# A change to a kernel

A Trainium2 kernel in raw Bass. Each change is traced through the code before it is run; then its result is given, and at the end why.

## The inputs

From the reference program:

~~~python
kernel_name = 'mk_decoder_postln_d1_seqx_r2_754a04'
~~~

The reference program's inputs, by name, type and shape:

~~~text
x: float32 [4, 2048, 512]
ctx_1024: float32 [4, 154, 512]
fside_1x16xSxS2_0: float32 [1, 16, 2048, 154]
L0_attn_Wq: float32 [512, 512]
L0_attn_Wk: float32 [512, 512]
L0_attn_fc1_w: float32 [16, 1]
L0_attn_fc1_b: float32 [16]
L0_attn_fc2_w: float32 [512, 16]
L0_attn_fc2_b: float32 [512]
L0_xattn_w_out: float32 [512, 512]
L0_ffn_W_in: float32 [512, 2048]
L0_ffn_b_in: float32 [2048]
L0_ffn_W_out: float32 [2048, 512]
L0_ffn_b_out: float32 [512]
~~~

## The kernel

This version passes the check below. Parts that the changes do not touch are left out, as marked.

~~~python
# ... lines 1 to 6 stand in the diff
BF16 = mybir.dt.bfloat16
ALU = mybir.AluOpType
ACT = mybir.ActivationFunctionType
AX = mybir.AxisListType
RMAX = bass.bass_isa.ReduceOp.max
P = 128
BATCH, SEQ, DIM = 4, 2048, 512
KEYS = 154
HEADS = 16
HD = DIM // HEADS
INNER = 16
FF = 2048
KC = DIM // P
BLK = 512
EPS = 1e-5
FC2_ROWS = 6 * (INNER + 1)
KPAD = 160
KTAIL = 32
# ... lines 25 to 32 stand in the diff
    YSCALE = 2.0 ** -8
    ZMAX = 5e17
    OVERFLOW = float(np.finfo(np.float32).max) * YSCALE ** 2
    JOBS = 2 * KC
    BF16_MAX = (2.0 - 2.0 ** -7) * 2.0 ** 127
    with ExitStack() as ctx:
# ... lines 39 to 49 stand in the diff
        fc1_wb = sb("fc1_wb", [P, INNER + 1], F32)
        fc1_bb = sb("fc1_bb", [P, INNER + 1], F32)
        fc2_f = sb("fc2_f", [FC2_ROWS, DIM], F32)
        fc2_part = sb("fc2_part", [FC2_ROWS, DIM], BF16)
        fc2_sum = sb("fc2_sum", [FC2_ROWS, DIM], F32)
# ... lines 55 to 65 stand in the diff
        part = sb("part", [P, 2, 4, 2], F32)
        o_sum = sb("o_sum", [P, 4], F32)
        pre = sb("pre", [P, 4, INNER + 1], F32)
        h_parts = sb("h_parts", [P, 4, FC2_ROWS], BF16)
        hT = sb("hT", [FC2_ROWS, BLK], BF16)
# ... lines 71 to 78 left out
        kb_stage = sb("kb_stage", [P, 4 * KEYS], F32)
# ... lines 80 to 89 left out
        consts_in = sem("consts_in")
        tables_in = sem("tables_in")
        x1_out = [sem(f"x1_out{i}") for i in range(2)]
        keys_in = sem("keys_in")
        ks_out = sem("ks_out")
        kb_out = sem("kb_out")
# ... lines 96 to 104 left out
        proj_done = sem("proj_done")
        raw_ready = sem("raw_ready")
        rope_products = sem("rope_products")
        rope_half = sem("rope_half")
        rope_ready = sem("rope_ready")
        scores_ready = sem("scores_ready")
        exp_done = sem("exp_done")
# ... lines 112 to 114 left out
        hT_ready = sem("hT_ready")
        a_ready = sem("a_ready")
        xs_ready = sem("xs_ready")
        y_ready = sem("y_ready")
# ... lines 119 to 128 left out
        PIECES = [(i, k0, min(1024, (i + 1) * P - k0)) for i in range(SEQ // P) for k0 in range(0, (i + 1) * P, 1024)]
        NPIECE = len(PIECES)
# ... lines 131 to 133 left out
        NBLOCKS = BATCH * BLOCKS
        def at(b, j, off):
            return b + (j + off) // BLOCKS, (j + off) % BLOCKS
        def inside(b, j):
            return not isinstance(b, int) or 0 <= b * BLOCKS + j < NBLOCKS
        def counts(value):
            return not isinstance(value, int) or value > 0
        def over_steps(eng, step):
            step(-1, BLOCKS - 1)
            for j in range(BLOCKS):
                step(0, j)
            with eng.Fori(1, BATCH - 1) as b:
                for j in range(BLOCKS):
                    step(b, j)
            for j in range(BLOCKS):
# ... lines 149 to 155 stand in the diff
            sp.dma_start(xc[:, 0], x_cols[0, :, 0:BLK].rearrange("(c p) t -> p c t", p=P)).then_inc(xc_in[0], 16)
            sp.dma_start(w_stage[:, 1], wq_cols.rearrange("(c p) o -> p c o", p=P)).then_inc(weights_in[1], 16)
            sp.dma_start(xc[:, 1], x_cols[0, :, BLK:2 * BLK].rearrange("(c p) t -> p c t", p=P)).then_inc(xc_in[1], 16)
            def step(b, j):
                if inside(*at(b, j, 2)) and not (isinstance(b, int) and b < 0):
                    nb, nj = at(b, j, 2)
                    sp.wait_ge(x_lo_ready, b * BLOCKS + j + 1)
                    sp.dma_start(xc[:, nj % 2], x_cols[bass.ds(nb, 1), :, nj * BLK:(nj + 1) * BLK].rearrange(
                        "b (c p) t -> p (b c) t", p=P)).then_inc(xc_in[nj % 2], 16)
                if inside(b, j):
                    n = b * BLOCKS + j if isinstance(b, int) else sp.snap(b * BLOCKS + j)
# ... lines 167 to 172 left out
        def _(pool):
            pool.memset(minus_half[:], -0.5).then_inc(consts_set, 1)
            pool.dma_start(ident_f[:], identity).then_inc(consts_in, 16)
            pool.dma_start(cos_sb[:], rope_cos.rearrange("(c p) t -> p c t", p=P)).then_inc(tables_in, 16)
            pool.dma_start(sin_sb[:], rope_sin.rearrange("(c p) t -> p c t", p=P)).then_inc(tables_in, 16)
            pool.dma_start(mask_sb[:], causal_bias).then_inc(consts_in, 16)
            pool.dma_start(fc2_f[:], fc2_stack).then_inc(consts_in, 16)
            pool.dma_start(fc2_pick[:], fc2_select).then_inc(consts_in, 16)
            pool.wait_ge(consts_set, 3)
            pool.dma_start(fc1_wb[:, 0:INNER], fc1_w.rearrange("d a -> a d").to_broadcast([P, INNER])).then_inc(consts_in, 16)
            pool.dma_start(fc1_bb[:, 0:INNER], fc1_b.rearrange("(a d) -> a d", a=1).to_broadcast([P, INNER])).then_inc(consts_in, 16)
            def root_and_store(b, j):
# ... lines 185 to 188 left out
                pool.tensor_tensor(stats[:, 3, :], var[:], minus_half[:], ALU.pow).then_inc(rstd_ready, 1)
                pool.wait_ge(x1_ready, 4 * (n + 1))
                pool.dma_start(x1_rows[bass.ds(b, 1), j * BLK:(j + 1) * BLK, :].rearrange("b (t p) d -> p (b t) d", p=P),
                               x1[:, j % 2]).then_inc(x1_out[j % 2], 16)
# ... lines 193 to 199 left out
            def split_keys(b, j):
# ... lines 201 to 204 left out
                if counts(n):
                    pool.wait_ge(ks_out, 16 * n)
                    pool.wait_ge(kb_out, 16 * n)
# ... lines 208 to 214 left out
                pool.dma_start(ks_dram[bass.ds(b, 1), :, j * 4 * KPAD:(j + 1) * 4 * KPAD].rearrange(
                    "b r k -> r (b k)"), ks16[:]).then_inc(ks_out, 16)
                pool.dma_start(kb_dram[bass.ds(b, 1), :, j * 4 * KEYS:(j + 1) * 4 * KEYS].rearrange(
                    "b r k -> r (b k)"), kb16[:]).then_inc(kb_out, 16)
                load_keys(*at(b, j, 1))
            def step(b, j):
                if isinstance(b, int) and b < 0:
# ... lines 222 to 232 stand in the diff
                if not inside(b, j):
                    return
                n = b * BLOCKS + j
                act.wait_ge(proj_done, n * JOBS + job + 1)
                if job % KC == 0 and counts(n * 2 + job // KC):
                    act.wait_ge(rope_ready, n * 2 + job // KC - 1)
                act.activation(raw[:, job // KC, job % KC, :], ps_proj[job % 2][:], ACT.Copy,
                               scale=1.0 / WSCALE).then_inc(raw_ready, 1)
            def exps(b, j, lo, hi):
                if not inside(b, j):
                    return
                for s in [s for s, piece in enumerate(PIECES) if piece[0] // 4 == j][lo:hi]:
                    i, k0, w = PIECES[s]
                    act.wait_ge(scores_ready, b * NPIECE + s + 1)
                    if i % 4 == 0 and k0 == 0 and counts(b * BLOCKS + j - 1):
                        act.wait_ge(o_ready, b * BLOCKS + j - 1)
                    if counts(b * NPIECE + s - 1):
                        act.wait_ge(exp_done, b * NPIECE + s - 1)
                    act.activation(exp_out[:, s % 2, 0:w], ps_s[s % 2][:, 0:w], ACT.Exp, scale=SCORE_SCALE,
                                   accum_out=part[:, j % 2, i % 4, k0 // 1024:k0 // 1024 + 1]).then_inc(exp_done, 1)
            def attn_relu(b, j):
                if not inside(b, j):
                    return
                n = b * BLOCKS + j
                act.wait_ge(pre_T, n + 1)
                if counts(n):
                    act.wait_ge(a_ready, 4 * n)
                act.activation(hT[:, :], ps_h16[0:FC2_ROWS, 0:BLK], ACT.Copy).then_inc(hT_ready, 1)
            def squares(b, j, t):
                if not inside(b, j):
                    return
                n = b * BLOCKS + j
                act.wait_ge(z_ready, 4 * n + t + 1)
                if counts(4 * n + t):
                    act.wait_ge(sq_ready, 4 * n + t)
                if t == 0 and counts(n):
                    act.wait_ge(var_ready, n)
                act.activation(sq_out[:], y[:, j % 2, t, :], ACT.Square,
                               accum_out=stats[:, 2, t:t + 1]).then_inc(sq_ready, 1)
            def scale_rows(b, j):
                if not inside(b, j):
                    return
                n = b * BLOCKS + j
                act.wait_ge(xr_in[j % 2], 16 * (b * 2 + j // 2 + 1))
                if counts(n):
                    act.wait_ge(y_ready, 4 * n)
                act.activation(xs[:], xr[:, j % 2], ACT.Copy, scale=YSCALE).then_inc(xs_ready, 1)
# ... lines 280 to 294 stand in the diff
            dve.memset(fc1_wb[:], 0.0).then_inc(consts_set, 1)
            dve.memset(fc1_bb[:], 1.0).then_inc(consts_set, 1)
# ... lines 297 to 304 left out
            def split(b, j):
# ... lines 306 to 308 left out
                if counts(n - 1):
                    dve.wait_ge(proj_done, (n - 1) * JOBS)
                dve.wait_ge(xc_in[j % 2], 16 * (b * 2 + j // 2 + 1))
                dve.tensor_copy(x_hi[:, j % 2], xc[:, j % 2]).then_inc(x_hi_ready, 1)
                dve.wait_ge(x_hi_ready, n + 1)
                dve.tensor_tensor(x_lo[:, j % 2], xc[:, j % 2], x_hi[:, j % 2], ALU.subtract).then_inc(x_lo_ready, 1)
            def rope_parts(b, j, m):
# ... lines 316 to 320 left out
                dve.wait_ge(raw_ready, n * JOBS + KC * (m + 1))
                if isinstance(n, int) and n == 0:
                    dve.wait_ge(tables_in, 32)
                if counts(2 * n + m):
                    dve.wait_ge(rope_ready, 2 * n + m)
                for q, (a, t) in enumerate(((x_1, cos_b), (x_2, sin_b), (x_2, cos_b), (x_1, sin_b))):
                    dve.tensor_tensor(rope_t[:, q], a, t, ALU.mult).then_inc(rope_products, 1)
            def rope_sums(b, j, m):
# ... lines 329 to 331 left out
                if m == 0:
                    dst = kT[:, :, j * BLK:(j + 1) * BLK]
                    if counts(b * NPIECE):
                        dve.wait_ge(scores_ready, b * NPIECE)
                else:
                    dst = qT[:, j % 2]
                    before, jb = at(b, j, -2)
                    if inside(before, jb):
                        dve.wait_ge(scores_ready, before * NPIECE + done_after[jb])
                dve.wait_ge(rope_products, 4 * r + 2)
                dve.tensor_tensor(dst[:, 0:2, :], rope_t[:, 0], rope_t[:, 1], ALU.subtract).then_inc(rope_half, 1)
                dve.wait_ge(rope_products, 4 * r + 4)
                dve.wait_ge(rope_half, r + 1)
                dve.tensor_tensor(dst[:, 2:4, :], rope_t[:, 2], rope_t[:, 3], ALU.add).then_inc(rope_ready, 1)
            def first_layer(b, j):
# ... lines 347 to 349 left out
                dve.wait_ge(exp_done, b * NPIECE + done_after[j])
# ... lines 351 to 376 left out
            def residual(b, j):
                if not inside(b, j):
                    return
                n = b * BLOCKS + j
                dve.wait_ge(xs_ready, n + 1)
                if counts(n):
                    dve.wait_ge(x1_ready, 4 * n)
                for t in range(4):
                    dve.wait_ge(a_ready, 4 * n + t + 1)
                    dve.scalar_tensor_tensor(out=y[:, j % 2, t, :], in0=ps_a[:], scalar=1.0,
                                             in1=xs[:, t, :], op0=ALU.mult, op1=ALU.add,
                                             accum_out=stats[:, 0, t:t + 1]).then_inc(y_ready, 1)
                    dve.wait_ge(y_ready, 4 * n + t + 1)
                    dve.tensor_scalar(stats[:, 1, t:t + 1], stats[:, 0, t:t + 1], -1.0 / DIM, None,
                                      ALU.mult).then_inc(mean_ready, 1)
                    dve.wait_ge(mean_ready, 4 * n + t + 1)
                    dve.tensor_scalar(y[:, j % 2, t, :], y[:, j % 2, t, :], stats[:, 1, t:t + 1], ZMAX,
                                      ALU.add, ALU.min).then_inc(z_half, 1)
                    dve.wait_ge(z_half, 4 * n + t + 1)
                    dve.tensor_scalar(y[:, j % 2, t, :], y[:, j % 2, t, :], -ZMAX, None,
                                      ALU.max).then_inc(z_ready, 1)
# ... lines 398 to 410 left out
            def normalise(b, j):
# ... lines 412 to 418 left out
                if counts(16 * (b * 2 + j // 2)):
                    dve.wait_ge(x1_out[j % 2], 16 * (b * 2 + j // 2))
# ... lines 421 to 426 left out
            dve.wait_ge(consts_in, 6 * 16)
# ... lines 428 to 442 left out
                dve.scalar_tensor_tensor(out=fc2_sb[:], in0=fc2_f[:], scalar=fc2_pick[:, 2:3], in1=fc2_sum[:],
                                         op0=ALU.mult, op1=ALU.add).then_inc(operands_ready, 1)
# ... lines 445 to 453 stand in the diff
                normalise(*at(b, j, -1))
                first_layer(b, j)
# ... lines 456 to 458 left out
        @block.tensor
        def _(pe):
            def project(b, j, m, o):
                if not inside(b, j):
                    return
                n = b * BLOCKS + j
                job = m * KC + o
# ... lines 466 to 469 left out
                if counts(n * JOBS + job - 1):
                    pe.wait_ge(raw_ready, n * JOBS + job - 1)
                terms = [(w, x_, c) for w, x_ in ((w_hi, x_hi), (w_lo, x_hi), (w_hi, x_lo)) for c in range(KC)]
                for s, (w, x_, c) in enumerate(terms):
# ... lines 474 to 486 stand in the diff
                        wh = min(BLK, w - h)
                        out = ps_s[s % 2][:, h:h + wh]
                        for c in range(KC):
                            if c == KC - 1 and k0 + h + wh == (i + 1) * P:
                                pe.matmul(ps_s[s % 2][:, h + wh - P:h + wh], ident_bf[:], mask_sb[:],
                                          start=False, stop=False)
                            mm = pe.matmul(out, qT[:, j % 2, c, (i % 4) * P:(i % 4 + 1) * P],
                                           kT[:, c, k0 + h:k0 + h + wh], start=(c == 0), stop=(c == KC - 1))
                    mm.then_inc(scores_ready, 1)
            def transpose_pre(b, j):
                if not inside(b, j):
                    return
                n = b * BLOCKS + j
                pe.wait_ge(pre_step, 9 * (n + 1))
                if counts(n):
                    pe.wait_ge(hT_ready, n)
                for t in range(4):
                    mm = pe.transpose(ps_h16[0:FC2_ROWS, t * P:(t + 1) * P], h_parts[:, t, :], ident_bf[:])
                mm.then_inc(pre_T, 1)
            def second_layer(b, j, t):
                if not inside(b, j):
                    return
                n = b * BLOCKS + j
                pe.wait_ge(hT_ready, n + 1)
                if isinstance(n, int) and n == 0 and t == 0:
                    pe.wait_ge(operands_ready, 9)
                if counts(4 * n + t):
                    pe.wait_ge(y_ready, 4 * n + t)
                pe.matmul(ps_a[:], hT[:, t * P:(t + 1) * P], fc2_sb[:], start=True, stop=True).then_inc(a_ready, 1)
# ... lines 516 to 533 stand in the diff
        def sb(name, shape, dt):
            return ctx.enter_context(nc.sbuf_tensor(name, shape, dt))
        def sem(name):
            return ctx.enter_context(nc.semaphore(name))
        def pair(name):
# ... lines 539 to 559 stand in the diff
        comb = sb("comb", [P, 2, 2, P], F32)
        comb_hi = sb("comb_hi", [P, 2, 2, P], F16)
        comb_lo = sb("comb_lo", [P, 2, 2, P], F16)
        combT = sb("combT", [P, 2, 2, KC, BLK], F16)
# ... lines 564 to 574 left out
        ps_m = [ctx.enter_context(nc.psum_tensor(f"ps_m{i}", [P, 512], F32)) for i in range(2)]
        ps_l = [ctx.enter_context(nc.psum_tensor(f"ps_l{i}", [P, 512], F32)) for i in range(2)]
        ps_o = [ctx.enter_context(nc.psum_tensor(f"ps_o{i}", [P, 512], F32)) for i in range(2)]
# ... lines 578 to 584 stand in the diff
        wo_in = sem("wo_in")
        half_set = sem("half_set")
# ... lines 587 to 592 left out
        bt_in = [sem(f"bt_in{g}") for g in range(GROUPS)]
# ... lines 594 to 602 left out
        exp_done = sem("exp_done2")
# ... lines 604 to 612 left out
        y_ready = sem("y_ready2")
        bn_ready = sem("bn_ready")
        mv_ready = sem("mv_ready")
        vare_ready = sem("vare_ready")
        rstd_ready = sem("rstd_ready2")
# ... lines 618 to 624 stand in the diff
        def inside(n, i):
            return not isinstance(n, int) or 0 <= 4 * n + i < QUARTERS
# ... lines 627 to 647 left out
        def first(n):
            return isinstance(n, int) and n == 0
# ... lines 650 to 652 left out
        def _(sp):
# ... lines 654 to 673 left out
                                       stack[:, t % 2].rearrange("p h d -> p (h d)")).then_inc(st_in[t % 2], 16)
            def load_x1(s, b, t):
# ... lines 676 to 681 stand in the diff
                sp.dma_start(x1t[:, t % 2], x1_rows[b].rearrange("(s t p) d -> s t p d", t=4, p=P)[
                    bass.ds(s, 1), t].rearrange("s p d -> p (s d)")).then_inc(x1_in[t % 2], 16)
            def load_residual(s, b, t):
# ... lines 685 to 687 left out
                if not (isinstance(s, int) and tile < 2):
                    sp.wait_ge(y_ready, tile - 1)
                sp.dma_start(xres[:, t % 2], x1_rows[b].rearrange("(n p) d -> n p d", p=P)[
                    bass.ds(4 * s + t, 1)].rearrange("n p d -> p (n d)")).then_inc(xres_in[t % 2], 16)
            def load_bias(s, g):
                sp.dma_start(bt_main[:, g], bias_main[4 * g:4 * g + 4].rearrange("h k (s t) -> k h s t", t=BLK)[
                    :, :, bass.ds(s, 1), :].rearrange("k h s t -> k h (s t)")).then_inc(bt_in[g], 16)
                sp.dma_start(bt_tail[:, g], bias_tail[g].rearrange("k (s t) -> k s t", t=BLK)[
                    :, bass.ds(s, 1), :].rearrange("k s t -> k (s t)")).then_inc(bt_in[g], 16)
            def load_kb(b, e):
                sp.dma_start(kb[:, e], kb_dram[b]).then_inc(kb_in[e], 16)
            def load_ks(b, e):
                rows = ks_dram[b].rearrange("r (h k) -> r h k", h=HEADS)
                sp.dma_start(ks[0:3 * HD, e], rows[0:3 * HD]).then_inc(ks_in[e], 16)
                sp.dma_start(ks[3 * HD:STACK, e], rows[3 * HD:STACK]).then_inc(ks_in[e], 16)
# ... lines 703 to 726 stand in the diff
                load_residual(*span_at(s, b, i, -6))
                if isinstance(s, int) and n == 0 and i < 2:
                    load_bias(0, 2 + i)
                if isinstance(s, int) and n == 0 and i == 2:
                    w_chunks = w_out.rearrange("(c p) n -> p c n", p=P)
# ... lines 732 to 735 left out
                if i == 0 and not (isinstance(s, int) and n >= UNITS - 2):
                    sp.wait_ge(mx_done, 32 * (n + 1))
                    load_kb((b + 2) % BATCH, b % 2)
# ... lines 739 to 752 left out
        def _(pool):
            pool.memset(minus_half[:], -0.5).then_inc(half_set, 1)
            def load_rows(s, t):
                pool.dma_start(b_rows[:, t], bias_rows.rearrange("h (s t p) k -> t p h s k", t=4, p=P)[
                    t, :, :, bass.ds(s, 1), :].rearrange("p h s k -> p h (s k)")).then_inc(rows_in[t], 16)
# ... lines 758 to 782 left out
            def finish(s, b, t):
# ... lines 784 to 791 left out
                pool.tensor_tensor(spacer[:], minus_half[:], minus_half[:], ALU.mult)
                pool.tensor_scalar(x2t[:, e], y[:, e], mv[:, e, 0:1], rstd[:, e:e + 1],
                                   ALU.subtract, ALU.mult).then_inc(x2_ready, 1)
# ... lines 795 to 802 stand in the diff
                combined_low(*span_at(s, b, i, -2))
                reciprocal_root(*span_at(s, b, i, -7))
                finish(*span_at(s, b, i, -7))
                low_half(*span_at(s, b, i, 6))
                if isinstance(s, int) and not 0 <= n < 4 * (UNITS // BATCH - 1):
                    pass
                elif b == 2:
                    pool.wait_ge(mx_done, 8 * (4 * (n + 1) + i + 1))
                    load_rows(s + 1, i)
            over_spans(pool, quarter)
            pool.wait_ge(amax_set, QUARTERS + 1)
            pool.dma_start(amax_x, amax_run[:]).then_inc(amax_out, 16)
# ... lines 815 to 818 left out
        def _(act):
# ... lines 820 to 837 left out
            def weights(n, g, k):
# ... lines 839 to 844 left out
                act.activation(pT[:, g % 2, k, :], logit[:, (g + k) % 4], ACT.Exp, scale=SCALE).then_inc(exp_done, 1)
# ... lines 846 to 872 left out
        @block.vector
        def _(dve):
            def maximum(nu, t, k):
# ... lines 876 to 881 left out
                dve.tensor_reduce(stack[:, t % 2, 2 * k:2 * k + 2, 3 * HD], ps_m[k % 2][:, 0:2 * KEYS].rearrange(
                    "p (h k) -> p h k", h=2), AX.X, ALU.max, negate=True).then_inc(mx_ready, 1)
            def add_bias(n, g, k):
                if not inside(n, g):
# ... lines 886 to 891 stand in the diff
                    dve.wait_ge(exp_done, at - 3)
                bias = bt_tail[:, g] if k == 0 else bt_main[:, g, k - 1]
                dve.tensor_tensor(logit[:, (g + k) % 4], ps_l[(5 * g + k) % 2][:], bias, ALU.add).then_inc(biased, 1)
            def normalise(nu, g, c):
# ... lines 896 to 898 left out
                o = ps_o[c][:, 0:8 * VW].rearrange("p (a w) -> p a w", w=VW)
# ... lines 900 to 909 left out
            def residual(nu, t):
                if not inside(nu, t):
                    return
                tile = 4 * nu + t
                s = t % 2
                dve.wait_ge(w_done, tile + 1)
                dve.wait_ge(xres_in[s], 16 * (2 * nu + t // 2 + 1))
                if not (isinstance(tile, int) and tile < 2):
                    dve.wait_ge(x2_ready, tile - 1)
                dve.scalar_tensor_tensor(out=y[:, s], in0=ps_w[:], scalar=1.0 / WSCALE, in1=xres[:, s],
                                         op0=ALU.mult, op1=ALU.add).then_inc(y_ready, 1)
                dve.wait_ge(y_ready, tile + 1)
                dve.bn_stats(bn[:, s], y[:, s]).then_inc(bn_ready, 1)
                dve.wait_ge(bn_ready, tile + 1)
                dve.memset(bn_spacer[:], 0.0)
                dve.bn_aggr(mv[:, s], bn[:, s]).then_inc(mv_ready, 1)
                dve.wait_ge(mv_ready, tile + 1)
                if not (isinstance(tile, int) and tile < 2):
                    dve.wait_ge(rstd_ready, tile - 1)
                dve.tensor_scalar(vare[:, s:s + 1], mv[:, s, 1:2], EPS, None, ALU.add).then_inc(vare_ready, 1)
            dve.wait_ge(consts_in, 16)
# ... lines 931 to 980 left out
        def _(pe):
            def max_pair(nu, t, eu, k):
# ... lines 983 to 985 left out
                if k == 0:
                    pe.wait_ge(qT_in[t % 2], 16 * (2 * nu + t // 2 + 1))
                    pe.wait_ge(kb_in[eu], 16 * (nu // 2 + 1))
                    pe.wait_ge(rows_in[t], 16 * (nu // 4 + 1))
                if not (isinstance(tile, int) and 8 * tile + k < 2):
                    pe.wait_ge(mx_ready, 8 * tile + k - 1)
                out = ps_m[k % 2][:, 0:2 * KEYS]
                pe.matmul(out, q_heads[:, t % 2, (k // 2) * P:(k // 2 + 1) * P],
                          kb[:, eu, 2 * k * KEYS:(2 * k + 2) * KEYS], start=True, stop=False)
                pe.matmul(out, ident_h[:], b_rows[:, t, 2 * k:2 * k + 2, :],
                          start=False, stop=True).then_inc(mx_done, 1)
            def logits(n, e, g, k):
# ... lines 998 to 1003 stand in the diff
                    pe.wait_ge(ks_in[e], 32 * (n // 2 + 1))
                if not (isinstance(at, int) and at < 2):
# ... lines 1006 to 1015 left out
            def values(nu, g, eu, t, part):
# ... lines 1017 to 1020 left out
                if part == 0 and t % 2 == 0:
                    pe.wait_ge(exp_done, 5 * (4 * nu + g + 1))
# ... lines 1023 to 1048 left out
            def project(nu, t, eu, c):
# ... lines 1050 to 1052 left out
                if c == 0:
                    pe.wait_ge(ct_ready, 4 * (nu + 1))
                    if first(tile):
                        pe.wait_ge(wo_ready, 4)
                    if not first(tile):
                        pe.wait_ge(y_ready, tile)
                for a, w in ((0, wo_hi), (1, wo_hi), (0, wo_lo)):
                    mm = pe.matmul(ps_w[:], combT[:, eu, a, c, t * P:(t + 1) * P], w[:, c, :],
                                   start=(c == 0 and a == 0 and w is wo_hi), stop=(c == KC - 1 and w is wo_lo))
# ... lines 1062 to 1069 stand in the diff
                for k in range(8):
                    max_pair(*at(n, i, 5), (e + (i + 5) // 4) % 2, k)
# ... lines 1072 to 1080 left out
def feed_forward_stage(nc, x2_rows, amax_x, w_in_rows, b_in, w_out_rows, b_out, identity, hidden, resid, out):
    NBLK = BATCH * SEQ // BLK
# ... lines 1083 to 1088 left out
    with ExitStack() as outer:
        def keep(name, shape, dt):
            return outer.enter_context(nc.sbuf_tensor(name, shape, dt))
# ... lines 1092 to 1097 left out
        hT_in = [outer.enter_context(nc.semaphore(f"hT_in{g}")) for g in range(FG)]
        with ExitStack() as ctx:
            def sb(name, shape, dt):
                return ctx.enter_context(nc.sbuf_tensor(name, shape, dt))
            def sem(name):
                return ctx.enter_context(nc.semaphore(name))
# ... lines 1104 to 1123 left out
            x_hi = sb("x_hi3", [P, 2, 4, DIM], F16)
            x_lo = sb("x_lo3", [P, 2, 4, DIM], F16)
# ... lines 1126 to 1131 left out
            consts_in = sem("consts_in3")
# ... lines 1133 to 1159 left out
            block = ctx.enter_context(nc.Block())
            @block.sync
            def _(sp):
# ... lines 1163 to 1169 left out
                sp.dma_start(ident_f[:], identity).then_inc(consts_in, 16)
                sp.dma_start(ax[:], amax_x).then_inc(ax_in, 16)
                sp.dma_start(b_in_sb[:], b_in).then_inc(consts_in, 16)
# ... lines 1173 to 1239 left out
            def _(act):
# ... lines 1241 to 1248 left out
                act.wait_ge(consts_in, 32)
# ... lines 1250 to 1272 left out
            def _(dve):
                dve.memset(amax_run[:], 0.0).then_inc(h_run, 1)
                dve.wait_ge(consts_in, 32)
# ... lines 1276 to 1303 left out
                def split(n, e):
# ... lines 1305 to 1315 left out
                    dve.tensor_scalar(x_hi[:, e], x_int[:], ROUND, None, ALU.subtract).then_inc(x_hi_ready, 1)
# ... lines 1317 to 1419 left out
        with ExitStack() as ctx:
            def sb(name, shape, dt):
                return ctx.enter_context(nc.sbuf_tensor(name, shape, dt))
            def sem(name):
                return ctx.enter_context(nc.semaphore(name))
# ... lines 1425 to 1428 left out
            minus_half = sb("minus_half4", [P, 1], F32)
# ... lines 1430 to 1451 left out
            y_ready = sem("y_ready4")
# ... lines 1453 to 1458 left out
            block = ctx.enter_context(nc.Block())
            @block.sync
            def _(sp):
# ... lines 1462 to 1466 left out
                def load_row(n, t):
                    if not (isinstance(n, int) and n == 0 and t < 2):
                        sp.wait_ge(y_ready, 4 * n + t - 1)
# ... lines 1470 to 1481 left out
            def _(pool):
                pool.memset(minus_half[:], -0.5).then_inc(half_set, 1)
                pool.wait_ge(half_set, 1)
                def root(n, t):
                    s = t % 2
                    pool.wait_ge(vare_ready, 4 * n + t + 1)
                    pool.tensor_tensor(rstd[:, s:s + 1], vare[:, s:s + 1], minus_half[:], ALU.pow).then_inc(rstd_ready, 1)
# ... lines 1489 to 1534 left out
            def _(dve):
# ... lines 1536 to 1561 left out
                def residual(n, t):
                    tile = 4 * n + t
                    s = t % 2
                    dve.wait_ge(o_done, tile + 1)
                    dve.wait_ge(xrb_in[s], 16 * (2 * n + t // 2 + 1))
                    if not (isinstance(n, int) and tile < 2):
                        dve.wait_ge(out_ready, tile - 1)
                    dve.scalar_tensor_tensor(out=y[:, s], in0=ps[t][:], scalar=o_scale[:], in1=xrb[:, s],
                                             op0=ALU.mult, op1=ALU.add).then_inc(y_ready, 1)
                    dve.wait_ge(y_ready, tile + 1)
                    dve.bn_stats(bn[:, s], y[:, s]).then_inc(bn_ready, 1)
                    dve.wait_ge(bn_ready, tile + 1)
                    dve.memset(bn_spacer[:], 0.0)
                    dve.bn_aggr(mv[:, s], bn[:, s]).then_inc(mv_ready, 1)
                    dve.wait_ge(mv_ready, tile + 1)
                    dve.tensor_scalar(vare[:, s:s + 1], mv[:, s, 1:2], EPS, None, ALU.add).then_inc(vare_ready, 1)
# ... lines 1578 to 1606 left out
            def _(pe):
                def blk(n, e):
                    for t in range(4):
                        if not (isinstance(n, int) and n == 0):
                            pe.wait_ge(y_ready, 4 * n + t - 3)
# ... lines 1612 to 1625 left out
def build(nc, x_rows, x_cols, wq_cols, wk_cols, fc1_w, fc1_b, fc2_stack, fc2_select, rope_cos, rope_sin, causal_bias,
          identity, key_stack, key_blocks, v_main, v_tail, bias_rows, bias_main, bias_tail, w_out,
          w_in_rows, b_in, w_out_rows, b_out, out):
    x1_rows = nc.dram_tensor("x1_rows", (BATCH, SEQ, DIM), F32).ap()
    x2_rows = nc.dram_tensor("x2_rows", (BATCH, SEQ, DIM), F32).ap()
    ks_dram = nc.dram_tensor("ks_dram", (BATCH, STACK, HEADS * KPAD), F16).ap()
    kb_dram = nc.dram_tensor("kb_dram", (BATCH, P, HEADS * KEYS), F16).ap()
# ... lines 1633 to 1642 stand in the diff
    angle = inv_freq[:, None] * np.arange(SEQ, dtype=np.float32)[None, :]
    return np.cos(angle).astype(np.dtype("bfloat16")), np.sin(angle).astype(np.dtype("bfloat16"))
def host_arrays(**inputs):
# ... lines 1646 to 1649 left out
    ctxk = arr["ctx_1024"].reshape(BATCH, KEYS, HEADS, HD)
    by_dim = ctxk.transpose(0, 3, 2, 1)
    key_stack = np.zeros((BATCH, STACK, HEADS, KPAD), np.float32)
    for r in range(3):
        key_stack[:, r * HD:(r + 1) * HD, :, :KEYS] = by_dim
    key_stack[:, 3 * HD, :, :KEYS] = 1.0
    key_blocks = np.zeros((BATCH, 4, HD, GROUPS, 4, KEYS), np.float32)
    v_main = np.ones((BATCH, P, HEADS, VW), np.float32)
    v_main[:, :, :, :HD] = ctxk[:, :P]
    v_tail = np.zeros((BATCH, 4, KTAIL, GROUPS, 4, VW), np.float32)
    bias_tail = np.full((GROUPS, 4, KTAIL, SEQ), -1e30, np.float32)
# ... lines 1661 to 1666 left out
    out = dict(
        key_stack=key_stack.reshape(BATCH, STACK, HEADS * KPAD),
        key_blocks=key_blocks.reshape(BATCH, P, HEADS * KEYS),
        v_main=v_main,
        v_tail=v_tail.reshape(BATCH, P, GROUPS, 4 * VW),
        bias_rows=bias,
        bias_main=bias[:, :, :P].transpose(0, 2, 1),
        bias_tail=bias_tail.reshape(GROUPS, P, SEQ),
        w_out=arr["L0_xattn_w_out"],
# ... lines 1676 to 1679 left out
        x_rows=arr["x"],
        x_cols=arr["x"].transpose(0, 2, 1),
        wq_cols=arr["L0_attn_Wq"].T,
        wk_cols=arr["L0_attn_Wk"].T,
        fc1_w=arr["L0_attn_fc1_w"],
        fc1_b=arr["L0_attn_fc1_b"],
        fc2_stack=np.tile(np.concatenate([arr["L0_attn_fc2_w"].T, arr["L0_attn_fc2_b"][None]]), (6, 1)),
        fc2_select=np.repeat(np.eye(3, dtype=np.float32)[[0, 1, 2, 0, 1, 0]], INNER + 1, axis=0),
        rope_cos=cos,
        rope_sin=sin,
        causal_bias=np.where(k > q, np.float32(-1e30), np.float32(0.0)).astype(np.dtype("bfloat16")),
        identity=np.eye(P, dtype=np.float32),
# ... lines 1692 to 1707 left out
~~~

## The check

Each version is built for the chip and then run in the instruction-level simulator with its race detector on. The run must end, and the outputs must be finite and agree with the reference within bounds. A version can fail by a data race, a semaphore race, a deadlock, NaN or inf, wrong values, a read of memory that it has not written, or a refusal by the build. The simulator fills memory that was never written with NaN and refuses most reads of bytes that still belong to an earlier tile. The race detector takes semaphore waits and drains, with what follows from them, as order. Queue order serves between TensorE's matmuls and transposes, except in the row-tile case below; on another engine it does not order a compute instruction's write after an earlier compute instruction's read, whatever the distance. It also counts as data races, when nothing orders them, two engines on one PSUM bank and 32-partition quadrant, reads included; two matmuls from different row tiles of one tiling mode into one bank and quadrant; and two Pool instructions in which different Q7 cores both read or both write the same 16 partitions, the cores being counted from each operand's start partition. A wait on an engine's compute instruction covers its earlier compute instructions. Most reads of SBUF or PSUM bytes last written under another tensor's name are refused, padding included.

## Change 1, to the kernel above

~~~diff
--- before.py
+++ after.py
@@ -1,6 +1,7 @@
 import numpy as np
 import concourse.bass as bass
 from concourse import mybir
+from collections import namedtuple
 from contextlib import ExitStack
 F32 = mybir.dt.float32
 F16 = mybir.dt.float16
@@ -25,8 +26,11 @@
 GROUPS = HEADS // 4
 VW = HD + 1
 STACK = 3 * HD + 1
+SelfAttentionDone = namedtuple("SelfAttentionDone", "x1_out ks_out kb_out proj_done raw_ready rope_ready exp_done "
+                               "hT_ready y_ready scores_ready a_ready blocks jobs pieces")
 def self_attention_stage(nc, x_rows, x_cols, wq_cols, wk_cols, fc1_w, fc1_b, fc2_stack, fc2_select,
-                         rope_cos, rope_sin, causal_bias, identity, key_stack, key_blocks, ks_dram, kb_dram, x1_rows):
+                         rope_cos, rope_sin, causal_bias, identity, key_stack, key_blocks, ks_dram, kb_dram, x1_rows, bias_rows, b_rows, rows_in,
+                         block, sems):
     BLOCKS = SEQ // BLK
     SCORE_SCALE = float(DIM) ** -0.5
     WSCALE = 64.0
@@ -39,11 +43,16 @@
         def sb(name, shape, dt):
             return ctx.enter_context(nc.sbuf_tensor(name, shape, dt))
         def sem(name):
-            return ctx.enter_context(nc.semaphore(name))
+            return sems.enter_context(nc.semaphore(name))
         w_hi = sb("w_hi", [P, 2, KC, DIM], F16)
         w_lo = sb("w_lo", [P, 2, KC, DIM], F16)
         cos_sb = sb("cos_sb", [P, 2, SEQ], BF16)
         sin_sb = sb("sin_sb", [P, 2, SEQ], BF16)
+        xc = sb("xc", [P, 2, KC, BLK], F32)
+        x_hi = sb("x_hi", [P, 2, KC, BLK], F16)
+        x_lo = sb("x_lo", [P, 2, KC, BLK], F16)
+        raw = sb("raw", [P, 2, KC, BLK], BF16)
+        rope_t = sb("rope_t", [P, 4, 2, BLK], BF16)
         mask_sb = sb("mask_sb", [P, P], BF16)
         ident_bf = sb("ident_bf", [P, P], BF16)
         ident_f = sb("ident_f", [P, P], F32)
@@ -55,11 +64,6 @@
         fc2_pick = sb("fc2_pick", [FC2_ROWS, 3], F32)
         fc2_sb = sb("fc2_sb", [FC2_ROWS, DIM], BF16)
         minus_half = sb("minus_half", [P, 4], F32)
-        xc = sb("xc", [P, 2, KC, BLK], F32)
-        x_hi = sb("x_hi", [P, 2, KC, BLK], F16)
-        x_lo = sb("x_lo", [P, 2, KC, BLK], F16)
-        raw = sb("raw", [P, 2, KC, BLK], BF16)
-        rope_t = sb("rope_t", [P, 4, 2, BLK], BF16)
         kT = sb("kT", [P, KC, SEQ], BF16)
         qT = sb("qT", [P, 2, KC, BLK], BF16)
         exp_out = sb("exp_out", [P, 2, 1024], BF16)
@@ -149,7 +153,6 @@
                 step(BATCH - 1, j)
             step(BATCH, 0)
         x_row_blocks = x_rows.rearrange("b (j t p) d -> (b j) p t d", t=4, p=P)
-        block = ctx.enter_context(nc.Block())
         @block.sync
         def _(sp):
             sp.dma_start(w_stage[:, 0], wk_cols.rearrange("(c p) o -> p c o", p=P)).then_inc(weights_in[0], 16)
@@ -222,11 +225,10 @@
                     load_keys(0, 0)
                 root_and_store(*at(b, j, -1))
                 split_keys(b, j)
+                if isinstance(b, int) and b == BATCH - 1:
+                    pool.dma_start(b_rows[:, j], bias_rows[:, j * P:(j + 1) * P, :].rearrange("h p k -> p h k")).then_inc(
+                        rows_in[j], 16)
             over_steps(pool, step)
-            for s in range(2):
-                pool.wait_ge(x1_out[s], 16 * NBLOCKS // 2)
-            pool.wait_ge(ks_out, 16 * NBLOCKS)
-            pool.wait_ge(kb_out, 16 * NBLOCKS)
         @block.scalar
         def _(act):
             def evacuate(b, j, job):
@@ -280,15 +282,18 @@
             def step(b, j):
                 for o in range(KC):
                     evacuate(*at(b, j, 1), o)
-                    if o > 0:
-                        squares(*at(b, j, -1), o - 1)
-                exps(b, j, 0, 2)
+                    if o == 0:
+                        attn_relu(*at(b, j, -1))
+                    if o > 1:
+                        squares(*at(b, j, -1), o - 2)
+                exps(b, j, 0, 1)
+                squares(*at(b, j, -1), 2)
+                exps(b, j, 1, 3)
                 squares(*at(b, j, -1), 3)
-                exps(b, j, 2, NPIECE)
+                exps(b, j, 3, NPIECE)
                 for o in range(KC):
                     evacuate(*at(b, j, 1), KC + o)
                 scale_rows(b, j)
-                attn_relu(b, j)
             over_steps(act, step)
         @block.vector
         def _(dve):
@@ -445,9 +450,9 @@
             def step(b, j):
                 if isinstance(b, int) and b == 0 and j == 0:
                     split_second_layer()
-                residual(*at(b, j, -1))
                 if inside(*at(b, j, 2)) and not (isinstance(b, int) and b < 0 and j < BLOCKS - 1):
                     split(*at(b, j, 2))
+                residual(*at(b, j, -1))
                 rope_parts(*at(b, j, 1), 0)
                 variance(*at(b, j, -1))
                 rope_sums(*at(b, j, 1), 0)
@@ -474,13 +479,12 @@
                     mm = pe.matmul(ps_proj[job % 2][:], w[:, m, c, o * P:(o + 1) * P], x_[:, j % 2, c, :],
                                    start=(s == 0), stop=(s == len(terms) - 1))
                 mm.then_inc(proj_done, 1)
-            def scores(b, j):
-                if not inside(b, j):
-                    return
-                pe.wait_ge(rope_ready, 2 * (b * BLOCKS + j + 1))
-                for s, (i, k0, w) in enumerate(PIECES):
-                    if i // 4 != j:
-                        continue
+            def scores(b, j, lo, hi):
+                if not inside(b, j):
+                    return
+                if lo == 0:
+                    pe.wait_ge(rope_ready, 2 * (b * BLOCKS + j + 1))
+                for s, (i, k0, w) in [(s, piece) for s, piece in enumerate(PIECES) if piece[0] // 4 == j][lo:hi]:
                     if counts(b * NPIECE + s - 1):
                         pe.wait_ge(exp_done, b * NPIECE + s - 1)
                     for h in range(0, w, BLK):
@@ -516,18 +520,27 @@
             def step(b, j):
                 for o in range(KC):
                     project(*at(b, j, 1), 0, o)
-                    second_layer(*at(b, j, -1), o)
+                    if o == 0:
+                        transpose_pre(*at(b, j, -1))
+                    else:
+                        second_layer(*at(b, j, -1), o - 1)
                 if isinstance(b, int) and b * BLOCKS + j == 0:
                     pe.wait_ge(consts_in, 6 * 16)
                     pe.wait_ge(operands_ready, 1)
-                scores(b, j)
+                scores(b, j, 0, 1)
+                second_layer(*at(b, j, -1), 3)
+                scores(b, j, 1, NPIECE)
                 for o in range(KC):
                     project(*at(b, j, 1), 1, o)
-                transpose_pre(b, j)
             over_steps(pe, step)
+    return SelfAttentionDone(x1_out=x1_out, ks_out=ks_out, kb_out=kb_out, proj_done=proj_done, raw_ready=raw_ready,
+                             rope_ready=rope_ready, exp_done=exp_done, hT_ready=hT_ready, y_ready=y_ready,
+                             scores_ready=scores_ready, a_ready=a_ready, blocks=NBLOCKS, jobs=NBLOCKS * JOBS,
+                             pieces=BATCH * NPIECE)
 def cross_attention_stage(nc, x1_rows, ks_dram, kb_dram, v_main, v_tail, bias_rows, bias_main, bias_tail,
-                          w_out, identity, x2_rows, amax_x):
+                          w_out, identity, x2_rows, amax_x, b_rows, rows_in, block, done):
     UNITS = BATCH * SEQ // BLK
+    BLOCKS = SEQ // BLK
     SCALE = float(HD) ** -0.5
     WSCALE = 64.0
     with ExitStack() as ctx:
@@ -539,21 +552,20 @@
             return [sem(f"{name}{i}") for i in range(2)]
         ident_f = sb("ident_f2", [P, P], F32)
         ident_h = sb("ident_h", [P, P], F16)
-        wo_hi = sb("wo_hi", [P, KC, DIM], F16)
-        wo_lo = sb("wo_lo", [P, KC, DIM], F16)
-        minus_half = sb("minus_half2", [P, 1], F32)
         kb = sb("kb", [P, 2, HEADS * KEYS], F16)
         ks = sb("ks", [STACK, 2, HEADS, KPAD], F16)
-        vm = sb("vm", [P, 2, HEADS, VW], F32)
-        vt = sb("vt", [P, 2, GROUPS, 4 * VW], F32)
-        bt_main = sb("bt_main", [P, GROUPS, 4, BLK], F32)
-        bt_tail = sb("bt_tail", [P, GROUPS, BLK], F32)
-        b_rows = sb("b_rows", [P, 4, HEADS, KEYS], F16)
         x1t = sb("x1t", [P, 2, DIM], F32)
         stack = sb("stack", [P, 2, HEADS, P], F16)
         q16 = sb("q16", [P, 2, DIM], F16)
         q_heads = sb("q_heads", [P, 2, DIM], F16)
         qs = sb("qs", [P, 2, HEADS, BLK], F16)
+        wo_hi = sb("wo_hi", [P, KC, DIM], F16)
+        wo_lo = sb("wo_lo", [P, KC, DIM], F16)
+        minus_half = sb("minus_half2", [P, 1], F32)
+        vm = sb("vm", [P, 2, HEADS, VW], F32)
+        vt = sb("vt", [P, 2, GROUPS, 4 * VW], F32)
+        bt_main = sb("bt_main", [P, GROUPS, 4, BLK], F32)
+        bt_tail = sb("bt_tail", [P, GROUPS, BLK], F32)
         logit = sb("logit", [P, 4, BLK], F32)
         pT = sb("pT", [P, 2, 5, BLK], F32)
         rsum = sb("rsum", [P, 2, 2, 4], F32)
@@ -578,7 +590,6 @@
         ps_w = ctx.enter_context(nc.psum_tensor("ps_w", [P, 512], F32))
         ps_t = ctx.enter_context(nc.psum_tensor("ps_t", [P, 512], F32))
         ps_t16 = ps_t[:, :].bitcast(F16)
-        rows_in = [sem(f"rows_in{t}") for t in range(4)]
         x2_out = pair("x2_out")
         amax_out = sem("amax_out")
         consts_in = sem("consts_in2")
@@ -618,7 +629,6 @@
         x2_ready = sem("x2_ready")
         amax_part = sem("amax_part")
         amax_set = sem("amax_set")
-        block = ctx.enter_context(nc.Block())
         QUARTERS = 4 * UNITS
         def at(n, i, off):
             return n + (i + off) // 4, (i + off) % 4
@@ -676,6 +686,7 @@
                 if not inside(4 * s + b, t):
                     return
                 tile = 4 * (4 * s + b) + t
+                sp.wait_ge(done.x1_out[s % 2], 16 * (2 * b + s // 2 + 1))
                 if not (isinstance(s, int) and tile < 2):
                     sp.wait_ge(high_ready, tile - 1)
                     sp.wait_ge(low_ready, tile - 1)
@@ -703,24 +714,32 @@
             def load_v(b, e):
                 sp.dma_start(vm[:, e], v_main[b]).then_inc(v_in[e], 16)
                 sp.dma_start(vt[:, e], v_tail[b]).then_inc(v_in[e], 16)
+            sp.wait_ge(done.proj_done, done.jobs)
+            sp.wait_ge(done.rope_ready, 2 * done.blocks)
             sp.dma_start(ident_f[:], identity).then_inc(consts_in, 16)
             load_x1(0, 0, 0)
+            sp.wait_ge(done.kb_out, 16 * BLOCKS)
             load_kb(0, 0)
             load_x1(0, 0, 1)
+            sp.wait_ge(done.ks_out, 16 * BLOCKS)
             load_ks(0, 0)
-            load_kb(1, 1)
-            load_x1(0, 0, 2)
-            load_bias(0, 0)
-            load_x1(0, 0, 3)
-            load_v(0, 0)
-            load_bias(0, 1)
             def quarter(s, b, i):
                 n = 4 * s + b
                 if 4 * n + i == -7:
                     sp.wait_ge(ident_ready, 2)
+                if 4 * n + i == -4:
+                    for j in range(2):
+                        sp.wait_ge(done.x1_out[j], 16 * done.blocks // 2)
+                    sp.wait_ge(done.ks_out, 16 * done.blocks)
+                    sp.wait_ge(done.kb_out, 16 * done.blocks)
+                    load_bias(0, 0)
+                    load_v(0, 0)
+                if 4 * n + i == -3:
+                    load_bias(0, 1)
+                    load_kb(1, 1)
                 turn_heads(*span_at(s, b, i, 6))
                 turn_stack(*span_at(s, b, i, 4))
-                if 4 * n + i >= -3:
+                if 4 * n + i >= -5:
                     load_x1(*span_at(s, b, i, 7))
                 if n < 0:
                     return
@@ -795,8 +814,6 @@
                 pool.wait_ge(x2_ready, tile + 1)
                 pool.dma_start(x2_rows[b].rearrange("(s t p) d -> s t p d", t=4, p=P)[
                     bass.ds(s, 1), t].rearrange("s p d -> p (s d)"), x2t[:, e]).then_inc(x2_out[e], 16)
-            for t in range(4):
-                load_rows(0, t)
             pool.wait_ge(half_set, 1)
             def quarter(s, b, i):
                 n = 4 * s + b
@@ -886,6 +903,11 @@
                     return
                 at = 20 * n + 5 * g + k
                 dve.wait_ge(lg_done, at + 1)
+                if first(n) and g == 0 and k == 0:
+                    for j in range(2):
+                        dve.wait_ge(done.x1_out[j], 16 * done.blocks // 2)
+                    dve.wait_ge(done.ks_out, 16 * done.blocks)
+                    dve.wait_ge(done.kb_out, 16 * done.blocks)
                 if k == 0:
                     dve.wait_ge(bt_in[g], 32 * (n // 4 + 1))
                 if not (isinstance(at, int) and at < 4):
@@ -998,6 +1020,10 @@
                 if not inside(n, g):
                     return
                 at = 20 * n + 5 * g + k
+                if first(n) and g == 0 and k == 0:
+                    pe.wait_ge(done.exp_done, done.pieces)
+                    pe.wait_ge(done.y_ready, 4 * done.blocks)
+                    pe.wait_ge(done.hT_ready, done.blocks)
                 if g == 0 and k == 0:
                     pe.wait_ge(st_in[0], 32 * (n + 1))
                     pe.wait_ge(st_in[1], 32 * (n + 1))
@@ -1062,8 +1088,8 @@
                 if c == KC - 1:
                     mm.then_inc(w_done, 1)
             PROJECT_AT = (1, 3, 5, 7)
-            pe.wait_ge(consts_in, 16)
             pe.wait_ge(ident_ready, 1)
+            pe.wait_ge(done.raw_ready, done.jobs)
             def quarter(n, i, e):
                 group = (*at(n, i, -1), (e + (i - 1) // 4) % 2)
                 tile = (*at(n, i, -6), (e + (i - 6) // 4) % 2)
@@ -1633,10 +1659,14 @@
     amax_x = nc.dram_tensor("amax_x", (P, 1), F32).ap()
     hidden = nc.dram_tensor("hidden", (BATCH * SEQ // BLK, 4, P, 4, BLK), F32).ap()
     resid = nc.dram_tensor("resid", (BATCH * SEQ // BLK, P, 4, DIM), F32).ap()
-    self_attention_stage(nc, x_rows, x_cols, wq_cols, wk_cols, fc1_w, fc1_b, fc2_stack, fc2_select, rope_cos, rope_sin,
-                         causal_bias, identity, key_stack, key_blocks, ks_dram, kb_dram, x1_rows)
-    cross_attention_stage(nc, x1_rows, ks_dram, kb_dram, v_main, v_tail, bias_rows, bias_main, bias_tail, w_out,
-                          identity, x2_rows, amax_x)
+    with nc.Block() as block, ExitStack() as sems:
+        rows_in = [sems.enter_context(nc.semaphore(f"rows_in{t}")) for t in range(4)]
+        b_rows = sems.enter_context(nc.sbuf_tensor("b_rows", [P, 4, HEADS, KEYS], F16, side="right"))
+        done = self_attention_stage(nc, x_rows, x_cols, wq_cols, wk_cols, fc1_w, fc1_b, fc2_stack, fc2_select, rope_cos,
+                                    rope_sin, causal_bias, identity, key_stack, key_blocks, ks_dram, kb_dram, x1_rows,
+                                    bias_rows, b_rows, rows_in, block, sems)
+        cross_attention_stage(nc, x1_rows, ks_dram, kb_dram, v_main, v_tail, bias_rows, bias_main, bias_tail, w_out,
+                              identity, x2_rows, amax_x, b_rows, rows_in, block, done)
     feed_forward_stage(nc, x2_rows, amax_x, w_in_rows, b_in, w_out_rows, b_out, identity, hidden, resid, out)
 def rope_tables():
     inv_freq = np.float32(32.0) ** (-np.arange(0, DIM, 2, dtype=np.float32) / np.float32(DIM))
~~~

### Trace

1. Hunks, in order.
 - The import and `SelfAttentionDone` carry twelve semaphores (`x1_out` is a pair) and three counts out of stage 1.
 - Stage 1 takes `bias_rows, b_rows, rows_in, block, sems`, and its semaphores now outlive it.
 - `xc`, `x_hi`, `x_lo`, `raw`, `rope_t` move up, behind `sin_sb`.
 - The stage's own Block goes. Pool fills `b_rows[:, j]` in batch 3, and Pool's three tail waits go.
 - ACT: `attn_relu` and `squares` move. DVE: `split` goes before `residual`. PE: `scores` gains `lo, hi`, and `transpose_pre` and `second_layer` move one step later.
 - Stage 2: SBUF is reordered, `b_rows` and `rows_in` come from outside, and waits on `done.*` are added on SP, DVE and PE. Pool's initial `load_rows` goes.
 - `build` puts both stages in one Block, with `b_rows` on the right side.

2. Does the stage 1 pipeline still run? Take block n as "prev". PE issues project 0, `transpose_pre(n)`, project 1, second 0, project 2, second 1, project 3, second 2, scores piece 0, second 3, the remaining scores. ACT issues evacuate 0, `attn_relu(n)`, evacuate 1, evacuate 2, squares 0, evacuate 3, squares 1, exps piece 0, squares 2, exps 1 and 2, squares 3, the rest. `attn_relu` needs `pre_T` n+1, which follows project 0 only. Squares 0 needs `z_ready` 4n+1, hence second 0, hence project 1, whose `raw_ready` need is 0 new jobs. Squares 1 needs second 1, after project 2, which needs one evacuation. No cycle there.

3. DVE's `residual(n)` runs all four t before `rope_parts`. Second 3 stands behind scores piece 0, which waits for `rope_ready` of the current block (made a step ago) and `exp_done` s-1 (the previous block's pieces). Neither needs DVE in this step. `variance` then needs squares 3, behind exps 1 and 2. Scores 1 and 2 need `exp_done` of pieces already issued on ACT. For a batch's first key block, `rope_sums` needs `scores_ready` of the whole batch; the rest of the scores need exps only. These close.

4. Ends: step(-1, 3) has prev (-1, 2), which `inside` drops. Step(4, 0) has prev (3, 3): transpose, four second layers, squares 0 to 3, with `exps` and `scores` returning. Totals reach `a_ready` 64, `y_ready` 64, `hT_ready` 16, `proj_done` 128, `raw_ready` 128, `rope_ready` 32, as `done` asks.

5. Does delaying the transpose expose `h_parts` to `first_layer` of the next block? In the same DVE step `residual(n)` first waits for `a_ready`, which follows `hT_ready` and `pre_T`. The overwrite is ordered. `split` ahead of `residual` waits `proj_done, (n - 1) * JOBS`, satisfied a step earlier by program order of the projections.

6. SBUF overlay, bytes per partition. Stage 1: `w_hi` 0–8192, `w_lo` to 16384, `cos_sb` to 24576, `sin_sb` to 32768, `xc` to 49152, `x_hi` to 57344, `x_lo` to 65536, `raw` to 73728, `rope_t` to 81920. Stage 2: identities 768, `kb` to 10624, `ks` to 20864, `x1t` to 24960, `stack` to 33152, `q16` and `q_heads` to 37248, `qs` to 70016, `wo_hi` and `wo_lo` to 78208, then `minus_half2`. In the printed lines, everything the early stage 2 phase writes lies inside projection and rope buffers. SP waits `proj_done` 128 and `rope_ready` 32 before its first DMA. The first covers PE's reads, the second DVE's reads of `cos_sb`, `sin_sb`, `xc`, `raw`, `rope_t`. DVE opens stage 2 with `consts_in`, which follows from that DMA.

7. Pool's `memset(minus_half[:], -0.5)` at 78208 has no new wait and lands in `rope_t`. Is it ordered? Pool's last stage 1 action, `root_and_store(3, 3)`, waits `x1_ready` 64, a DVE increment after every rope instruction. A wait on an engine's compute instruction covers its earlier compute instructions, so it is.

8. `vm` 78240–82464, `vt` to 86688 and `bt_main` to 119456 reach the mask, second layer weights, `kT`, `qT`. Their loads now stand at position -4, behind final `x1_out`, `ks_out`, `kb_out`. Final `x1_out` implies `x1_ready`, then all DVE work, then `a_ready` and `exp_done`. `logit` and `pT` are written behind DVE's new waits in `add_bias(0, 0, 0)`. A left-out DVE initialisation such as `amax_run` could lie higher; its address and place are not printed.

9. PSUM: the Trainium skill counts any two engines on one bank and quadrant as a collision. Stage 2 `ps_m` is first written after `raw_ready` 128, which frees `ps_proj`. `ps_l` and later are written after `exp_done` (scores banks), `y_ready` 64 (`ps_a`) and `hT_ready` 16 (`ps_h16`). Stage 1's bank order is left out, but the waits fit `ps_proj` first.

10. DRAM: `load_x1` waits `done.x1_out[s % 2]` for 16 * (2b + s // 2 + 1); block (3, 0) asks 112, its seventh even store, correct. `ks_out` and `kb_out` at 64 cover batch 0, and Pool never has two blocks' stores open on them. The skill's warning about two DMAs in flight sharing one semaphore does not bite.

11. `b_rows`: batch 3 writes `b_rows[:, j]` from rows j·128 on, the slice that `load_rows(0, j)` took, with `rows_in[j]` at 16. The tensor is new and at its own address. Space: stage 1 gains 19712 bytes; its total cannot be formed with lines 71 to 89 partly missing.

12. Is `s` in `done.x1_out[s % 2]` ever a loop register? A list cannot be indexed by one. `bass.ds(s, 1)` hints at a register, while SP's unguarded `if n < 0:` and `4 * n + i >= -3`, present in the passing code, hint at integers. `over_spans` and the line that drives SP's `quarter` are left out; this stays open.

13. SP order at the start: `ident_ready` 2 at -7, turns at -6, tile 2 of `x1t` at -5 behind `high_ready` 1, then the big waits at -4. None is met only by something later on SP.

14. Weighing: no cycle and no unordered overlay is found in the printed lines. The riskiest new access is stage 2's early use of stage 1's bytes, closed by `sp.wait_ge(done.rope_ready, 2 * done.blocks)` and the `x1_ready` wait on Pool. Left open are the build questions in steps 11 and 12. The forecast is a pass, with a build refusal as the main alternative.

Verdict before the run: it passes the check (chance of passing: 62 in 100).

### Result

The version passed the check. It also gave the right result on a Trainium2 chip.

## Why change 1 passed

A near version deadlocked:

~~~text
DeadlockException: Deadlock detected!
simulate(): machine quiescent with 5 timeline(s) still parked — deadlock:
  Core 0: SP waits for ACT, ACT waits for SP.
  The program has branches, so an instruction said to be still to come may never run.
  Core 0: SP is stuck at I-5147 (EventSemaphore, just before kernel.py:671): q16_ready (Sem170) is 2 and must be >= 3. ACT I-7171 (Activation, kernel.py:845) would add 1, but comes 1 instruction after I-7170, where ACT is stuck; 29 more instructions would add to it.
[cut]
~~~

From that version to this one:

~~~diff
--- before.py
+++ after.py
@@ -740,5 +740,5 @@
                 turn_heads(*span_at(s, b, i, 6))
                 turn_stack(*span_at(s, b, i, 4))
-                if 4 * n + i >= -3:
+                if 4 * n + i >= -5:
                     load_x1(*span_at(s, b, i, 7))
                 if n < 0:
~~~

The change shortens the opening loads. `load_x1(0, 0, 2)` and `load_x1(0, 0, 3)` leave SP's prologue, so only tiles 0 and 1 of `x1t` are loaded before `quarter` begins. Inside it, `load_x1(*span_at(s, b, i, 7))` at position p = 4n+i loads tile p+7. The gate must therefore open at -5 to reach tile 2, then tile 3 at -4. `if 4 * n + i >= -5:` does exactly that.

The near version kept `>= -3`, whose first load is tile 4. Tiles 2 and 3 were then loaded nowhere. `turn_heads(*span_at(s, b, i, 6))` takes tile 2 at -4, one position before the gate opens. The message fits: SP was stuck with `q16_ready` at 2, needing 3, and ACT, stuck at I-7170, was waiting for SP. That SP's wait stands in `turn_heads` and that ACT's wait is the one for tile 2's x1 load are likely, since both lines are left out.

In this version tile 2 is loaded at -5, after `turn_heads` of tile 1 and before that of tile 2. Of its own waits, `done.x1_out[0]` at 16 was already met before tile 0's load, and `high_ready` and `low_ready` at 1 concern tile 0. The rule comes from the code and the message: a load must precede, on its queue, any wait that needs that load's consumer. The stage overlap rests on the `done` waits. The version passed the simulator and, as a separate result, ran right on a chip.

The trace in hindsight. Step 13 decided it, but thinly. It places "tile 2 of `x1t` at -5", which is right, yet never sets the two removed preloads against the moved gate, and step 1 omits both edits.

Step 1 is also wrong that `second_layer` moves one step later: it stays in the step after its block, second 0 to 2 one projection slot later and second 3 behind scores piece 0, and only `transpose_pre` moves into the next step. In step 4, `a_ready` does reach 64, but no wait on `done` asks for it.

Step 8 is false in "Their loads now stand at position -4" for all of `bt_main`: only group 0 loads there; group 1 loads at -3 and groups 2 and 3 at n = 0, i = 0 and 1. All still follow the big waits.

The byte sums in step 6 and the 19712 bytes in step 11 recount correctly. The result settles step 11's space and step 12's `s % 2` as building, and shows no fault from the unseen initialisation in step 8. Steps 8, 9, 11 and 12 rested partly on left-out lines.

To carry over. When prologue loads are removed from a software-pipelined kernel, list which tile each remaining prologue load and each gated loop position fetches, and check that every tile is loaded before the same queue waits on work that needs it.
